# A change to a kernel

A Trainium2 kernel in raw Bass. Each change is traced through the code before it is run; then its result is given, and at the end why.

## The inputs

From the reference program:

~~~python
kernel_name = 'mk_conv_preact_d2_conv_nchw256_49dd4a'
_drawn_inputs = setup_inputs
def setup_inputs(seed: int = 0):
    np.random.seed(seed)
    _w = jnp.asarray
    def _rec_inputs():
        import jax
        import jax.numpy as jnp
        _gk = jax.random.key(seed)
        x = -0.0002023 + 1 * jax.random.normal(jax.random.fold_in(_gk, 1), (8, 256, 56, 56), jnp.float32)
        return x
    x = _rec_inputs()
    def _L0_conv_setup():
        import jax, jax.numpy as jnp
        import numpy as np
        KH, KW = (3, 3)
        PAD = 1
        STRIDE = 1
        IN_CH, OUT_CH = (256, 256)
        SPARSITY = 0.9
        key = jax.random.key(seed)
        kx, kw, km = jax.random.split(key, 3)
        x = jax.random.normal(kx, (8, IN_CH, 56, 56), dtype=jnp.float32)
        in_feats = IN_CH * KH * KW
        w_dense = jax.random.normal(kw, (OUT_CH, in_feats), dtype=jnp.float32) * 0.05
        mask = (jax.random.uniform(km, (OUT_CH, in_feats)) > SPARSITY).astype(jnp.float32)
        weight = w_dense * mask
        return {'x': x, 'weight': weight}
    _L0_conv_all = _L0_conv_setup()
    _L0_conv_in = {k: v for k, v in _L0_conv_all.items() if k in ('weight', )}
    del _L0_conv_all
    def _L1_conv_setup():
        import jax, jax.numpy as jnp
        from jax import lax
        import numpy as np
        WS = 4
        DIM = 8
        HEADS = 32
        TOT = 256
        CIN = 256
        COUT = 256
        NS = 1
        BN_EPS = 1e-05
        def _avg_pool5(x):
            s = lax.reduce_window(x, 0.0, lax.add, (1, 1, 5, 5), (1, 1, 1, 1), [(0, 0), (0, 0), (2, 2), (2, 2)])
            return s / 25.0
        key = jax.random.key(seed)
        k0, k1, k2 = jax.random.split(key, 3)
        B, H, W = (4, 192, 192)
        x = jax.random.normal(k0, (B, CIN, H, W), jnp.float32)
        qkv_w = jax.random.normal(k1, (3 * TOT, CIN), jnp.float32) * 0.02
        proj_w = jax.random.normal(k2, (COUT, TOT * (1 + NS)), jnp.float32) * 0.02
        bn_gamma = jnp.ones((COUT,), jnp.float32)
        bn_beta = jnp.zeros((COUT,), jnp.float32)
        bn_mean = jnp.zeros((COUT,), jnp.float32)
        bn_var = jnp.ones((COUT,), jnp.float32)
        return {'x': x, 'qkv_w': qkv_w, 'proj_w': proj_w, 'bn_gamma': bn_gamma, 'bn_beta': bn_beta, 'bn_mean': bn_mean, 'bn_var': bn_var}
    _L1_conv_all = _L1_conv_setup()
    _L1_conv_in = {k: v for k, v in _L1_conv_all.items() if k in ('qkv_w', 'proj_w', 'bn_gamma', 'bn_beta', 'bn_mean', 'bn_var', )}
    del _L1_conv_all
    return {
        "x": x,
        "L0_conv_weight": _L0_conv_in["weight"],
        "L1_conv_qkv_w": _L1_conv_in["qkv_w"],
        "L1_conv_proj_w": _L1_conv_in["proj_w"],
        "L1_conv_bn_gamma": _L1_conv_in["bn_gamma"],
        "L1_conv_bn_beta": _L1_conv_in["bn_beta"],
        "L1_conv_bn_mean": _L1_conv_in["bn_mean"],
        "L1_conv_bn_var": _L1_conv_in["bn_var"],
    }
def setup_inputs(seed=0):
    import zlib
    import numpy as np
    out = dict(_drawn_inputs(seed))
    spreads = {'L1_conv_bn_gamma': (1.0, 0.6),
     'L1_conv_bn_beta': (0.0, 0.1),
     'L1_conv_bn_mean': (0.0, 0.1),
     'L1_conv_bn_var': (1.0, 0.6)}
    factors = {}
    for name, (base, spread) in spreads.items():
        noise = np.random.default_rng([zlib.crc32(name.encode()), seed]).standard_normal(out[name].shape)
        drawn = base * np.exp(spread * noise) if base else spread * noise
        out[name] = jnp.asarray(drawn.astype(out[name].dtype))
    for name, factor in factors.items():
        out[name] = (out[name] * factor).astype(out[name].dtype)
    return out
~~~

## The kernel

This version passes the check below. Parts that the changes do not touch are left out, as marked.

~~~python
import numpy as np
import concourse.bass as bass
from concourse import mybir
from contextlib import ExitStack
F32 = mybir.dt.float32
F32R = mybir.dt.float32r
ALU = mybir.AluOpType
ACT = mybir.ActivationFunctionType
B, C, H, W = 8, 256, 56, 56
P = 128
KT = C // P
MT = C // P
HW = H * W
TAPS = 3
PADW = W + 2
PRODUCTS = (1, 2, 0, 3)
PARTS = ((0, 0), (0, 1), (1, 0))
PAIRS = W // 2
CONV_H = 14
CONV_CHUNKS = H // CONV_H
CONV_IN = CONV_H + 2
CONV_N = CONV_H * PAIRS
CONV_D = KT * CONV_IN * PAIRS
CONV_STEPS = CONV_CHUNKS * len(PRODUCTS)
XP_STEPS = 2 * CONV_CHUNKS - 1
TAPS_K = KT * TAPS * C
WS = 4
TOK = WS * WS
WIN_PER_ROW = W // WS
ROWS = H // WS
ROW_TOK = WIN_PER_ROW * TOK
NWIN = WIN_PER_ROW // 2
TT = NWIN * TOK
TILES = 2 * ROWS
CHUNKS = TILES // 4
CHUNK = HW // CHUNKS
DIM = 8
G = 2 * C // P
HEADS_G = P // DIM
QUADS = P // 32
HEADS_Q = 32 // DIM
KVW = QUADS * HEADS_Q * (DIM + 1)
QW = HEADS_Q * (DIM + 1)
SLOTS = NWIN + 1
GN_GROUP = C // 32
GN_EPS = 1e-5
BN_EPS = 1e-5
DEN_EPS = 1e-15
POOL_SCALE = 1.0 / 25.0
BATCHES = ((0, 3), (3, 2), (5, 2))
T_A = 4
DMA = 16
CONSTS = 9
BANK_Q = 0
BANK_TA = 1
BANK_KV = 2
BANK_S = (3, 4)
BANK_O = (5, 6, 7)
BANK_TB = 7
BANK_C = ((5, 6), (3, 4))
PLACE = {"act": ((0, 0), (0, 1), (1, 0)), "pool": ((0, 2), (0, 3)), "dve": ((1, 1), (1, 2), (1, 3))}
def build(nc, x, w_conv, w_q, w_kv, w_proj, bn, gavg, pool_m, ident, hmask, vinit, out):
    ctx = ExitStack()
    with ctx:
        def sb(name, shape, dtype=F32):
            return ctx.enter_context(nc.sbuf_tensor(name, shape, dtype))
        def sem(name):
            return ctx.enter_context(nc.semaphore(name))
# ... lines 69 to 71 left out
        wp = sb("wp", [P, G, C])
        bnp = sb("bnp", [P, 4, MT])
        gav = sb("gav", [P, P])
# ... lines 75 to 77 left out
        xs = sb("xs", [P, 2, KT, HW])
        xp = sb("xp", [P, KT, CONV_IN, PADW])
        dp = sb("dp", [P, 2, 2, CONV_D], F32R)
        st0 = sb("st0", [P, KT, CHUNKS, 6])
        st1 = sb("st1", [P, KT, 2 * CONV_CHUNKS, 6])
        mv = sb("mv", [P, KT, 2])
        dev = sb("dev", [P, 8, KT])
        gn0 = sb("gn0", [P, 2, KT])
        gn1 = sb("gn1", [P, 2, KT])
        bni = sb("bni", [P, MT])
        bns = sb("bns", [P, MT])
# ... lines 89 to 103 left out
        at = sb("at", [P, G, 2, ROW_TOK])
        yb = sb("yb", [P, MT, ROW_TOK])
        ps = ctx.enter_context(nc.psum_tensor("ps", [P, 8, 512], F32))
# ... lines 107 to 110 left out
        wouter = xp[:].rearrange("p k y x -> p (k y x)")[:, 0:TAPS_K].rearrange("p (a o) -> p a o", o=C)
        wprod = (wraw[:, :, 0, :], wsum, wraw[:, :, 1, :], wraw[:, :, 2, :])
        x_loaded = sem("x_loaded")
        w_loaded = sem("w_loaded")
        c_loaded = sem("c_loaded")
        ve_loaded = sem("ve_loaded")
        stored = sem("stored")
        conv_done = sem("conv_done")
        gsum_done = sem("gsum_done")
# ... lines 120 to 125 left out
        proj_done = sem("proj_done")
# ... lines 127 to 129 left out
        placed = {e: sem("placed_" + e) for e in PLACE}
        q_ready = sem("q_ready")
        qraw_ready = sem("qraw_ready")
        at_ready = sem("at_ready")
        y_ready = sem("y_ready")
# ... lines 135 to 138 left out
        conv_added = sem("conv_added")
# ... lines 140 to 145 left out
        gn_step = sem("gn_step")
        gn_var = sem("gn_var")
        st0_done = sem("st0_done")
        st1_done = sem("st1_done")
# ... lines 150 to 156 left out
        ao_ready = sem("ao_ready")
# ... lines 158 to 160 left out
        out_ready = sem("out_ready")
        block = ctx.enter_context(nc.Block())
        N_ACT, N_POOL, N_DVE = (len(PLACE[e]) for e in ("act", "pool", "dve"))
        def slots(eng, b, slot, last):
            slot(b * TILES - 1, b * ROWS, -1, b, 0, last)
            for t in range(4):
                slot(b * TILES + t, b * ROWS, t, b, 0, last)
            with eng.Fori(1, CHUNKS - 1) as c:
                for t in range(4):
                    slot(b * TILES + c * 4 + t, b * ROWS + c * 2, 4 + t, b, c, last)
            for i in range(TILES - 4, TILES + 3):
                slot(b * TILES + i, b * ROWS + (i // 4) * 2, i, b, i // 4, last)
        def grow(R0, i, r):
            return R0 + (r - (2 * (i // 4) if i >= 0 else 0))
        def lrow(c, i, r):
            return c * 2 + (r - (2 * (i // 4) if i >= 0 else 0))
        def xs_row(par, mt, row, n=ROW_TOK):
            return xs[:, bass.ds(par, 1), mt, bass.ds(row * ROW_TOK, n)]
        def alone(eng, value):
            value = value if isinstance(value, int) else eng.to_reg(value)
            eng.wait_ge(c_loaded, DMA)
            return value
        @block.sync
        def _(sp):
            def load_x(img):
                for kt in range(KT):
                    sp.dma_start(xs[:, bass.ds(img % 2, 1), kt, :],
                                 x[bass.ds(img, 1), kt * P:(kt + 1) * P, :].rearrange("o p n -> p o n")).then_inc(x_loaded, DMA)
            sp.dma_start(wspace[:, 0:TAPS * TAPS_K], w_conv).then_inc(w_loaded, DMA)
            load_x(0)
            for dst, src in ((gav, gavg), (bnp, bn)):
                sp.dma_start(dst[:], src).then_inc(c_loaded, DMA)
            for dst, src in ((wq, w_q), (wkv, w_kv), (wp, w_proj), (poolm, pool_m), (idn, ident), (hm, hmask)):
                sp.dma_start(dst[:], src).then_inc(c_loaded, DMA)
            sp.dma_start(ve[:], vinit).then_inc(c_loaded, DMA)
            sp.wait_ge(c_loaded, CONSTS * DMA)
            sp.wait_ge(x_loaded, KT * DMA)
            sp.wait_ge(w_ready, len(PRODUCTS))
            load_x(1)
            def slot(T, R0, i, b, c, last):
                if i + 1 < TILES:
                    par = (i + 1) % 2
                    sp.wait_ge(vp_ready, alone(sp, T + 2))
                    if i >= 0:
                        sp.wait_ge(ktv_done, alone(sp, 2 * T + 2))
                    for w in range(NWIN):
                        sp.dma_start(ve[w * TOK:(w + 1) * TOK, w].rearrange("p h c -> p (h c)"),
                                     raw[w * TOK:(w + 1) * TOK, par, C:3 * C]).then_inc(ve_loaded, DMA)
                if i % 2 == 0 and 0 <= (i - 4) // 2 < ROWS:
                    r = (i - 4) // 2
                    sp.wait_ge(out_ready, alone(sp, grow(R0, i, r) + 1))
                    row = lrow(c, i, r)
                    for mt in range(MT):
                        sp.dma_start(out[bass.ds(b, 1), mt * P:(mt + 1) * P, bass.ds(row * ROW_TOK, ROW_TOK)]
                                     .rearrange("o p n -> p o n"),
                                     xs_row(b % 2, mt, row)).then_inc(stored, DMA)
            with sp.Fori(0, B - 2) as b:
                slots(sp, b, slot, False)
                sp.wait_ge(stored, alone(sp, (b + 1) * (MT * ROWS * DMA)))
                load_x(b + 2)
            with sp.Fori(B - 2, B) as b:
                slots(sp, b, slot, False)
            sp.wait_ge(stored, B * MT * ROWS * DMA)
        @block.tensor
        def _(pe):
            def conv(img):
                with pe.Fori(0, CONV_CHUNKS) as c:
                    for kk, k in enumerate(PRODUCTS):
                        v = (img * CONV_CHUNKS + c) * len(PRODUCTS) + kk
                        pe.wait_ge(d_low, v + 1)
                        for mt in range(MT):
                            pe.wait_ge(conv_added, 2 * v + mt + 1)
                            n = 0
                            for part_w, part_d in PARTS:
                                for kt in range(KT):
                                    for dy in range(TAPS):
                                        d0 = (kt * CONV_IN + dy) * PAIRS
                                        last = nc.tensor.matmul(
                                            ps[:, BANK_C[kk % 2][mt], 0:CONV_N],
                                            wc[:, part_w, k, kt * TAPS + dy, mt * P:(mt + 1) * P],
                                            dp[:, kk % 2, part_d, d0:d0 + CONV_N],
                                            start=(n == 0), stop=(n == len(PARTS) * KT * TAPS - 1))
                                        n += 1
                            last.then_inc(conv_done, 1)
            def group_sums(n):
                for s in range(2):
                    pe.wait_ge(gn_in, 2 * n + s + 1)
                    src = mv[:, :, 0] if s == 0 else dev[:, 1, :]
                    nc.tensor.matmul(ps[:, BANK_Q, s * KT:(s + 1) * KT], gav[:], src,
                                     start=True, stop=True).then_inc(gsum_done, 1)
            def slot(T, R0, i, b, c, last_image):
                par1, par = (i + 1) % 2, i % 2
# ... lines 253 to 280 left out
                                    ps[32 * g:32 * g + 32, BANK_O[n], (w - w0) * KVW:(w - w0 + 1) * KVW],
                                    qs[:, g, rp, o:o + 2 * TOK], kvb[:, g, w, :], start=True, stop=True)
                        last.then_inc(att_done, 1)
                if i + 1 < TILES:
                    pe.wait_ge(raw_ready, T + 2)
                    nc.tensor.matmul(ps[0:TT, BANK_KV, :], poolm[:], raw[:, par1, 0:2 * C],
                                     start=True, stop=True).then_inc(pool_done, 1)
                if 0 <= i < TILES:
                    for h in range(2):
# ... lines 290 to 311 left out
                if 1 <= i <= TILES:
                    for n, (w0, w1) in enumerate(((0, T_A), (T_A, NWIN))):
                        pe.wait_ge(ao_ready, 3 * T + (n - 1))
                        if n == 0 and i >= 2:
                            pe.wait_ge(at_ready, 2 * T - 3)
                        for w in range(w0, w1):
                            last = nc.tensor.transpose(ps[:, BANK_TA if n == 0 else BANK_TB, (w - w0) * P:(w - w0 + 1) * P],
                                                       ao[:, w, :], idn[:])
                        last.then_inc(tr_done, 1)
                if i % 2 == 0 and 0 <= (i - 4) // 2 < ROWS:
                    r = (i - 4) // 2
                    pe.wait_ge(at_ready, 2 * T - 4)
                    if i == TILES and not last_image:
                        pe.wait_ge(gn_var, 2 * b + 3)
                    if i < TILES:
                        pe.wait_ge(q_ready, grow(R0, i, i // 2) + 1)
                        pe.wait_ge(qraw_ready, grow(R0, i, i // 2) + 1)
                    else:
                        pe.wait_ge(y_ready, grow(R0, i, r))
                    for mt in range(MT):
                        for g in range(G):
                            last = nc.tensor.matmul(ps[:, BANK_Q, mt * ROW_TOK:(mt + 1) * ROW_TOK],
                                                    wp[:, g, mt * P:(mt + 1) * P], at[:, g, r % 2, :],
                                                    start=(g == 0), stop=(g == G - 1))
                    last.then_inc(proj_done, 1)
                if i == TILES - 1 and not last_image:
                    pe.wait_ge(y_ready, grow(R0, i, (i - 5) // 2) + 1)
                    group_sums(2 * b + 2)
            pe.wait_ge(c_loaded, CONSTS * DMA)
            group_sums(0)
            pe.wait_ge(w_ready, len(PRODUCTS))
            conv(0)
            group_sums(1)
            with pe.Fori(0, B - 1) as b:
                slots(pe, b, slot, False)
                conv(b + 1)
                pe.wait_ge(y_ready, (b + 1) * ROWS)
                pe.wait_ge(at_ready, (b + 1) * (2 * TILES))
                group_sums(2 * b + 3)
            slots(pe, B - 1, slot, True)
        @block.scalar
        def _(act):
            def root(n):
                act.wait_ge(gn_var, n + 1)
                nc.scalar.activation(dev[:, 3, :], dev[:, 2, :], ACT.Sqrt).then_inc(root_ready, 1)
            def split(v, kk, first=False):
                act.wait_ge(d_ready, v + 1)
                if not first:
                    act.wait_ge(conv_done, 2 * v - 2)
                nc.scalar.copy(dp[:, kk % 2, 0, :], dt[kk % 2]).then_inc(d_high, 1)
            def split_rest(img):
                with act.Fori(0, CONV_CHUNKS - 1) as c:
                    for kk in range(4):
                        split(img * CONV_STEPS + c * 4 + 2 + kk, kk)
                for kk in (2, 3):
                    split(img * CONV_STEPS + CONV_STEPS - 4 + kk, kk)
            def slot(T, R0, i, b, c, last_image):
# ... lines 369 to 391 left out
                if i % 2 == 1 and i + 1 < TILES:
# ... lines 393 to 399 left out
                    if i >= 1:
                        act.wait_ge(qsum_ready, grow(R0, i, r))
                    nc.scalar.copy(qraw[:], ps[:, BANK_Q, 0:MT * ROW_TOK]).then_inc(qraw_ready, 1)
                if 1 <= i <= TILES:
                    j = i - 1
                    rp, off = (j // 2) % 2, (j % 2) * TT
                    for n, (w0, w1) in enumerate(((0, T_A), (T_A, NWIN))):
                        act.wait_ge(tr_done, 2 * T + (n - 1))
                        src = ps[:, BANK_TA if n == 0 else BANK_TB, 0:(w1 - w0) * P]
                        nc.scalar.copy(
                            at[:, :, rp, off + w0 * TOK:off + w1 * TOK].rearrange("p g (w t) -> p w g t", t=TOK),
                            src.rearrange("p (w g t) -> p w g t", g=G, t=2 * TOK)[:, :, :, 0:TOK]).then_inc(at_ready, 1)
                if i % 2 == 0 and 0 <= (i - 4) // 2 < ROWS:
                    r = (i - 4) // 2
                    act.wait_ge(proj_done, grow(R0, i, r) + 1)
                    if r >= 1:
                        act.wait_ge(out_ready, grow(R0, i, r))
                    for mt in range(MT):
                        last = nc.scalar.activation(yb[:, mt, :], ps[:, BANK_Q, mt * ROW_TOK:(mt + 1) * ROW_TOK],
                                                    ACT.Identity, bias=bns[:, mt:mt + 1], scale=bni[:, mt:mt + 1])
                    last.then_inc(y_ready, 1)
                if i == TILES and not last_image:
                    root(2 * b + 2)
                if i == TILES + 1 and not last_image:
                    for kk in range(2):
                        split((b + 1) * CONV_STEPS + kk, kk)
            act.wait_ge(bn_step, 1)
            nc.scalar.activation(bnt[:, 1, :], bnt[:, 0, :], ACT.Sqrt).then_inc(bn_ready, 1)
            act.wait_ge(w_loaded, DMA)
            for n, k in enumerate((0, 3, 1, 2)):
                if n >= 2:
# ... lines 431 to 437 left out
            act.wait_ge(bn_step, 6)
            act.wait_ge(c_loaded, CONSTS * DMA)
            with act.Fori(0, B - 1) as b:
                slots(act, b, slot, False)
                act.wait_ge(out_ready, (b + 1) * ROWS)
                act.wait_ge(qsum_ready, (b + 1) * ROWS)
                split_rest(b + 1)
                root(2 * b + 3)
            slots(act, B - 1, slot, True)
        @block.vector
        def _(dve):
            def flat(ap):
                return ap.rearrange("p o n -> p (o n)")
            def step(n, k, ins):
                ins.then_inc(gn_step, 1)
                dve.wait_ge(gn_step, 8 * n + k)
            def group_norm_start(n, stats, dst):
                for kt in range(KT):
                    last = nc.vector.bn_aggr(mv[:, kt, :], stats[:, kt, :, :].rearrange("p c s -> p (c s)"))
                last.then_inc(gn_in, 1)
                dve.wait_ge(gn_in, 2 * n + 1)
                dve.wait_ge(gsum_done, 2 * n + 1)
                step(n, 1, nc.vector.tensor_copy(dst[:, 0, :], ps[:, BANK_Q, 0:KT]))
                step(n, 2, nc.vector.tensor_tensor(dev[:, 0, :], mv[:, :, 0], dst[:, 0, :], ALU.subtract))
                step(n, 3, nc.vector.tensor_tensor(dev[:, 7, :], dev[:, 0, :], dev[:, 0, :], ALU.mult))
                nc.vector.tensor_tensor(dev[:, 1, :], dev[:, 7, :], mv[:, :, 1], ALU.add).then_inc(gn_in, 1)
                dve.wait_ge(gsum_done, 2 * n + 2)
                nc.vector.tensor_scalar(dev[:, 2, :], ps[:, BANK_Q, KT:2 * KT], GN_EPS, None,
                                        ALU.add).then_inc(gn_var, 1)
            def group_norm_end(n, dst):
                dve.wait_ge(gn_var, n + 1)
                dve.wait_ge(root_ready, n + 1)
                step(n, 4, nc.vector.reciprocal(dev[:, 4, :], dev[:, 3, :]))
                step(n, 5, nc.vector.tensor_tensor(dev[:, 5, :], dev[:, 4, :], dev[:, 2, :], ALU.mult))
                step(n, 6, nc.vector.tensor_tensor(dev[:, 6, :], dev[:, 5, :], dev[:, 3, :], ALU.add))
                step(n, 7, nc.vector.tensor_scalar(dev[:, 7, :], dev[:, 6, :], 0.5, None, ALU.mult))
                step(n, 8, nc.vector.reciprocal(dst[:, 1, :], dev[:, 7, :]))
            def stats_x(par, c):
                for kt in range(KT):
                    last = nc.vector.bn_stats(st0[:, kt, bass.ds(c, 1), :].rearrange("p o s -> p (o s)"),
                                              flat(xs[:, bass.ds(par, 1), kt, bass.ds(c * CHUNK, CHUNK)]))
                return last
            def fill_xp(par, row, rows, to):
                for kt in range(KT):
                    last = nc.vector.tensor_scalar(
                        xp[:, kt, to:to + rows, 1:W + 1],
                        xs[:, bass.ds(par, 1), kt, bass.ds(row * W, rows * W)].rearrange("p o (y x) -> p (o y) x", x=W),
                        gn0[:, 0, kt:kt + 1], gn0[:, 1, kt:kt + 1], ALU.subtract, ALU.mult)
                return last
            def first_chunk(img, par):
                nc.vector.memset(xp[:, :, 0, :], 0.0)
                fill_xp(par, 0, CONV_IN - 1, 1).then_inc(xp_ready, 1)
# ... lines 490 to 496 left out
            def product_inputs(img, c, kk, first=False):
                if kk == 0:
                    dve.wait_ge(xp_ready, alone(dve, img * XP_STEPS + c * 2 + 1))
                if not first:
                    dve.wait_ge(d_low, alone(dve, (img * CONV_CHUNKS + c) * 4 + kk - 1))
                d = [xp[:, :, :, j:j + W - 1:2].rearrange("p k y x -> p (k y) x") for j in range(4)]
                in0, in1, op = ((d[0], d[2], ALU.subtract), (d[1], d[2], ALU.add),
                                (d[2], d[1], ALU.subtract), (d[1], d[3], ALU.subtract))[PRODUCTS[kk]]
                nc.vector.tensor_tensor(dt[kk % 2].rearrange("p (y x) -> p y x", x=PAIRS),
                                        in0, in1, op).then_inc(d_ready, 1)
            def low_parts(v, kk):
                dve.wait_ge(d_high, v + 1)
                nc.vector.tensor_tensor(dp[:, kk % 2, 1, :], dt[kk % 2], dp[:, kk % 2, 0, :].bitcast(F32),
                                        ALU.subtract).then_inc(d_low, 1)
            def conv_start(img, par):
                first_chunk(img, par)
                product_inputs(img, 0, 0, first=True)
                product_inputs(img, 0, 1, first=True)
                low_parts(img * CONV_STEPS, 0)
            def conv(img):
                par = img % 2
                def chunk(c, left):
                    for kk, k in enumerate(PRODUCTS):
                        v = (img * CONV_CHUNKS + c) * 4 + kk
                        if left or kk < 3:
                            low_parts(v + 1, (kk + 1) % 4)
                        if left and kk == 2:
                            next_chunk(img, par, c, left == 1)
                        if left or kk < 2:
                            product_inputs(img, c + (kk + 2) // 4, (kk + 2) % 4)
                        for mt in range(MT):
                            dve.wait_ge(conv_done, 2 * v + mt + 1)
                            if k != PRODUCTS[0]:
                                dve.wait_ge(conv_added, 2 * v + mt + 3)
                            pair = flat(xs[:, bass.ds(par, 1), mt, bass.ds(c * (CONV_H * W), CONV_H * W)]) \
                                .rearrange("p (n e) -> p n e", e=2)
                            for e, op in {0: ((0, ALU.add),), 1: ((0, ALU.add), (1, ALU.add)),
                                          2: ((0, ALU.add), (1, ALU.subtract)), 3: ((1, ALU.subtract),)}[k]:
                                last = nc.vector.tensor_tensor(pair[:, :, e], pair[:, :, e],
                                                               ps[:, BANK_C[kk % 2][mt], 0:CONV_N], op)
                            last.then_inc(conv_added, 1)
                    for mt in range(MT):
                        dve.wait_ge(conv_added, alone(dve, 2 * v + mt + 5))
                        for half in range(2):
                            last = nc.vector.bn_stats(
                                st1[:, mt, bass.ds(2 * c + half, 1), :].rearrange("p o s -> p (o s)"),
                                flat(xs[:, bass.ds(par, 1), mt, bass.ds(c * (CONV_H * W) + half * CONV_N, CONV_N)]))
                        last.then_inc(st1_done, 1)
                with dve.Fori(0, CONV_CHUNKS - 2) as c:
                    chunk(c, 2)
                chunk(CONV_CHUNKS - 2, 1)
                chunk(CONV_CHUNKS - 1, 0)
                dve.wait_ge(st1_done, alone(dve, (img + 1) * (CONV_CHUNKS * MT)))
# ... lines 550 to 557 left out
            def slot(T, R0, i, b, c, last_image):
# ... lines 559 to 584 left out
                            ao[:, w0:w0 + nw, :].rearrange("p w (h m) -> p w h m", m=DIM), o[:, :, :, 0:DIM],
                            rcp[:, w0:w0 + nw, :].unsqueeze(3).to_broadcast([P, nw, HEADS_G, DIM]),
                            ALU.mult).then_inc(ao_ready, 1)
                if 0 <= i < TILES:
                    for h in range(2):
                        dve.wait_ge(ktv_done, 2 * T + (h + 1))
                        if i >= 1:
# ... lines 592 to 617 left out
                                            qsum[:].rearrange("p (m n) -> p m n", m=MT),
                                            POOL_SCALE, 0.0, ALU.mult, ALU.max).then_inc(qp_ready, 1)
                if not last_image:
                    if i % 4 == 1 and i < TILES:
                        if i == 1:
                            dve.wait_ge(x_loaded, (b + 2) * (KT * DMA))
                        stats_x((b + 1) % 2, c).then_inc(st0_done, 1)
                    if i == TILES - 1:
                        dve.wait_ge(st0_done, alone(dve, (b + 1) * CHUNKS))
                        group_norm_start(2 * b + 2, st0, gn0)
                    if i == TILES:
                        group_norm_end(2 * b + 2, gn0)
                        dve.wait_ge(tr_done, 2 * T)
                        conv_start(b + 1, (b + 1) % 2)
            nc.vector.memset(kvb[:], 0.0).then_inc(set_up, 1)
            nc.vector.memset(qs[:, :, :, ROW_TOK:], 0.0).then_inc(set_up, 1)
            dve.wait_ge(set_up, 2)
            dve.wait_ge(c_loaded, CONSTS * DMA)
            nc.vector.tensor_scalar(bnt[:, 0, :], bnp[:, 3, :], BN_EPS, None, ALU.add).then_inc(bn_step, 1)
            dve.wait_ge(bn_step, 1)
# ... lines 638 to 655 left out
            def w_do(n, ins):
                ins.then_inc(w_step, 1)
                dve.wait_ge(w_step, n)
# ... lines 659 to 670 left out
            nc.vector.memset(xp[:], 0.0).then_inc(set_up, 1)
            dve.wait_ge(x_loaded, KT * DMA)
            for c in range(CHUNKS):
                stats_x(0, c).then_inc(st0_done, 1)
            dve.wait_ge(st0_done, CHUNKS)
            dve.wait_ge(conv_added, 4)
            group_norm_start(0, st0, gn0)
            group_norm_end(0, gn0)
            dve.wait_ge(set_up, 3)
            conv_start(0, 0)
            conv(0)
            group_norm_start(1, st1, gn1)
            group_norm_end(1, gn1)
# ... lines 684 to 690 left out
        def _(pool):
            def slot(T, R0, i, b, c, last_image):
# ... lines 693 to 705 left out
                if i % 2 == 1 and i + 1 < TILES:
# ... lines 707 to 732 left out
                    nc.gpsimd.tensor_tensor(srow[:, :, 1:3, :],
                                            srow[:, :, 0:1, :].to_broadcast([P, MT * WIN_PER_ROW, 2, WS]),
                                            row[:, :, 3:4, :].to_broadcast([P, MT * WIN_PER_ROW, 2, WS]),
                                            ALU.add).then_inc(qsum_ready, 1)
                if i % 2 == 0 and 0 <= (i - 4) // 2 < ROWS:
                    r = (i - 4) // 2
                    pool.wait_ge(y_ready, grow(R0, i, r) + 1)
                    if i < TILES:
                        pool.wait_ge(placed["pool"], N_POOL * (T + 1))
                    for mt in range(MT):
                        xrow = xs_row(b % 2, mt, lrow(c, i, r)) \
                            .rearrange("p o (r w c) -> p (o w) r c", r=WS, c=WS)
                        last = nc.gpsimd.tensor_tensor(
                            xrow, yb[:, mt, :].rearrange("p (w r c) -> p w r c", r=WS, c=WS), xrow, ALU.add)
                    last.then_inc(out_ready, 1)
            with pool.Fori(0, B) as b:
                slots(pool, b, slot, False)
def kernel(x, L0_conv_weight, L1_conv_qkv_w, L1_conv_proj_w, L1_conv_bn_gamma, L1_conv_bn_beta,
           L1_conv_bn_mean, L1_conv_bn_var):
    import concourse.bacc as bacc
    from concourse.bass_utils import run_bass_kernel_spmd
    def channels_first(w, split):
        return np.ascontiguousarray(w.reshape((split, P) + w.shape[1:]).swapaxes(0, 1))
# ... lines 756 to 777 left out
    args = [nc.dram_tensor(n, a.shape, F32, kind="ExternalInput").ap() for n, a in arrays.items()]
    out = nc.dram_tensor("out", (B, C, H, W), F32, kind="ExternalOutput").ap()
# ... lines 780 to 783 left out
~~~

## The check

Each version is built for the chip and then run in the instruction-level simulator with its race detector on. The run must end, and the outputs must be finite and agree with the reference within bounds. A version can fail by a data race, a semaphore race, a deadlock, NaN or inf, wrong values, a read of memory that it has not written, or a refusal by the build. The simulator fills memory that was never written with NaN and refuses most reads of bytes that still belong to an earlier tile. The race detector takes semaphore waits and drains, with what follows from them, as order. Queue order serves between TensorE's matmuls and transposes, except in the row-tile case below; on another engine it does not order a compute instruction's write after an earlier compute instruction's read, whatever the distance. It also counts as data races, when nothing orders them, two engines on one PSUM bank and 32-partition quadrant, reads included; two matmuls from different row tiles of one tiling mode into one bank and quadrant; and two Pool instructions in which different Q7 cores both read or both write the same 16 partitions, the cores being counted from each operand's start partition. A wait on an engine's compute instruction covers its earlier compute instructions. Most reads of SBUF or PSUM bytes last written under another tensor's name are refused, padding included.

## Change 1, to the kernel above

~~~diff
--- before.py
+++ after.py
@@ -49,6 +49,7 @@
 POOL_SCALE = 1.0 / 25.0
 BATCHES = ((0, 3), (3, 2), (5, 2))
 T_A = 4
+HEAD = (ROWS - 2) * ROW_TOK
 DMA = 16
 CONSTS = 9
 BANK_Q = 0
@@ -57,6 +58,7 @@
 BANK_S = (3, 4)
 BANK_O = (5, 6, 7)
 BANK_TB = 7
+BANK_G, G0 = 5, 448
 BANK_C = ((5, 6), (3, 4))
 PLACE = {"act": ((0, 0), (0, 1), (1, 0)), "pool": ((0, 2), (0, 3)), "dve": ((1, 1), (1, 2), (1, 3))}
 def build(nc, x, w_conv, w_q, w_kv, w_proj, bn, gavg, pool_m, ident, hmask, vinit, out):
@@ -111,6 +113,7 @@
         wouter = xp[:].rearrange("p k y x -> p (k y x)")[:, 0:TAPS_K].rearrange("p (a o) -> p a o", o=C)
         wprod = (wraw[:, :, 0, :], wsum, wraw[:, :, 1, :], wraw[:, :, 2, :])
         x_loaded = sem("x_loaded")
+        x_tail_loaded = sem("x_tail_loaded")
         w_loaded = sem("w_loaded")
         c_loaded = sem("c_loaded")
         ve_loaded = sem("ve_loaded")
@@ -161,15 +164,19 @@
         out_ready = sem("out_ready")
         block = ctx.enter_context(nc.Block())
         N_ACT, N_POOL, N_DVE = (len(PLACE[e]) for e in ("act", "pool", "dve"))
-        def slots(eng, b, slot, last):
+        def first_slots(b, slot, last):
             slot(b * TILES - 1, b * ROWS, -1, b, 0, last)
             for t in range(4):
                 slot(b * TILES + t, b * ROWS, t, b, 0, last)
+        def later_slots(eng, b, slot, last):
             with eng.Fori(1, CHUNKS - 1) as c:
                 for t in range(4):
                     slot(b * TILES + c * 4 + t, b * ROWS + c * 2, 4 + t, b, c, last)
-            for i in range(TILES - 4, TILES + 3):
+            for i in range(TILES - 4, TILES + 1):
                 slot(b * TILES + i, b * ROWS + (i // 4) * 2, i, b, i // 4, last)
+        def slots(eng, b, slot, last):
+            first_slots(b, slot, last)
+            later_slots(eng, b, slot, last)
         def grow(R0, i, r):
             return R0 + (r - (2 * (i // 4) if i >= 0 else 0))
         def lrow(c, i, r):
@@ -182,12 +189,20 @@
             return value
         @block.sync
         def _(sp):
-            def load_x(img):
+            def load_x(img, part):
+                lo, hi, loaded = ((0, HEAD, x_loaded), (HEAD, HW, x_tail_loaded))[part]
                 for kt in range(KT):
-                    sp.dma_start(xs[:, bass.ds(img % 2, 1), kt, :],
-                                 x[bass.ds(img, 1), kt * P:(kt + 1) * P, :].rearrange("o p n -> p o n")).then_inc(x_loaded, DMA)
+                    sp.dma_start(xs[:, bass.ds(img % 2, 1), kt, lo:hi],
+                                 x[bass.ds(img, 1), kt * P:(kt + 1) * P, lo:hi].rearrange("o p n -> p o n")).then_inc(loaded, DMA)
+            def store_row(b, n, row):
+                sp.wait_ge(out_ready, alone(sp, n + 1))
+                for mt in range(MT):
+                    sp.dma_start(out[bass.ds(b, 1), mt * P:(mt + 1) * P, bass.ds(row * ROW_TOK, ROW_TOK)]
+                                 .rearrange("o p n -> p o n"),
+                                 xs_row(b % 2, mt, row)).then_inc(stored, DMA)
             sp.dma_start(wspace[:, 0:TAPS * TAPS_K], w_conv).then_inc(w_loaded, DMA)
-            load_x(0)
+            load_x(0, 0)
+            load_x(0, 1)
             for dst, src in ((gav, gavg), (bnp, bn)):
                 sp.dma_start(dst[:], src).then_inc(c_loaded, DMA)
             for dst, src in ((wq, w_q), (wkv, w_kv), (wp, w_proj), (poolm, pool_m), (idn, ident), (hm, hmask)):
@@ -195,8 +210,10 @@
             sp.dma_start(ve[:], vinit).then_inc(c_loaded, DMA)
             sp.wait_ge(c_loaded, CONSTS * DMA)
             sp.wait_ge(x_loaded, KT * DMA)
+            sp.wait_ge(x_tail_loaded, KT * DMA)
             sp.wait_ge(w_ready, len(PRODUCTS))
-            load_x(1)
+            load_x(1, 0)
+            load_x(1, 1)
             def slot(T, R0, i, b, c, last):
                 if i + 1 < TILES:
                     par = (i + 1) % 2
@@ -206,20 +223,25 @@
                     for w in range(NWIN):
                         sp.dma_start(ve[w * TOK:(w + 1) * TOK, w].rearrange("p h c -> p (h c)"),
                                      raw[w * TOK:(w + 1) * TOK, par, C:3 * C]).then_inc(ve_loaded, DMA)
-                if i % 2 == 0 and 0 <= (i - 4) // 2 < ROWS:
+                if i % 2 == 0 and 0 <= (i - 4) // 2 < ROWS - 2:
                     r = (i - 4) // 2
-                    sp.wait_ge(out_ready, alone(sp, grow(R0, i, r) + 1))
-                    row = lrow(c, i, r)
-                    for mt in range(MT):
-                        sp.dma_start(out[bass.ds(b, 1), mt * P:(mt + 1) * P, bass.ds(row * ROW_TOK, ROW_TOK)]
-                                     .rearrange("o p n -> p o n"),
-                                     xs_row(b % 2, mt, row)).then_inc(stored, DMA)
+                    store_row(b, grow(R0, i, r), lrow(c, i, r))
+            def last_rows(b):
+                for row in (ROWS - 2, ROWS - 1):
+                    store_row(b, b * ROWS + row, row)
+            first_slots(0, slot, False)
             with sp.Fori(0, B - 2) as b:
-                slots(sp, b, slot, False)
+                later_slots(sp, b, slot, False)
+                sp.wait_ge(stored, alone(sp, (b * ROWS + ROWS - 2) * (MT * DMA)))
+                load_x(b + 2, 0)
+                last_rows(b)
+                first_slots(b + 1, slot, False)
                 sp.wait_ge(stored, alone(sp, (b + 1) * (MT * ROWS * DMA)))
-                load_x(b + 2)
-            with sp.Fori(B - 2, B) as b:
-                slots(sp, b, slot, False)
+                load_x(b + 2, 1)
+            later_slots(sp, B - 2, slot, False)
+            last_rows(B - 2)
+            slots(sp, B - 1, slot, True)
+            last_rows(B - 1)
             sp.wait_ge(stored, B * MT * ROWS * DMA)
         @block.tensor
         def _(pe):
@@ -242,11 +264,11 @@
                                             start=(n == 0), stop=(n == len(PARTS) * KT * TAPS - 1))
                                         n += 1
                             last.then_inc(conv_done, 1)
-            def group_sums(n):
-                for s in range(2):
+            def group_sums(n, steps=(0, 1)):
+                for s in steps:
                     pe.wait_ge(gn_in, 2 * n + s + 1)
                     src = mv[:, :, 0] if s == 0 else dev[:, 1, :]
-                    nc.tensor.matmul(ps[:, BANK_Q, s * KT:(s + 1) * KT], gav[:], src,
+                    nc.tensor.matmul(ps[:, BANK_G, G0 + s * KT:G0 + (s + 1) * KT], gav[:], src,
                                      start=True, stop=True).then_inc(gsum_done, 1)
             def slot(T, R0, i, b, c, last_image):
                 par1, par = (i + 1) % 2, i % 2
@@ -318,25 +340,26 @@
                             last = nc.tensor.transpose(ps[:, BANK_TA if n == 0 else BANK_TB, (w - w0) * P:(w - w0 + 1) * P],
                                                        ao[:, w, :], idn[:])
                         last.then_inc(tr_done, 1)
-                if i % 2 == 0 and 0 <= (i - 4) // 2 < ROWS:
+                if i % 2 == 0 and 0 <= (i - 4) // 2 < ROWS - 2:
                     r = (i - 4) // 2
                     pe.wait_ge(at_ready, 2 * T - 4)
-                    if i == TILES and not last_image:
-                        pe.wait_ge(gn_var, 2 * b + 3)
                     if i < TILES:
                         pe.wait_ge(q_ready, grow(R0, i, i // 2) + 1)
                         pe.wait_ge(qraw_ready, grow(R0, i, i // 2) + 1)
-                    else:
-                        pe.wait_ge(y_ready, grow(R0, i, r))
-                    for mt in range(MT):
-                        for g in range(G):
-                            last = nc.tensor.matmul(ps[:, BANK_Q, mt * ROW_TOK:(mt + 1) * ROW_TOK],
-                                                    wp[:, g, mt * P:(mt + 1) * P], at[:, g, r % 2, :],
-                                                    start=(g == 0), stop=(g == G - 1))
-                    last.then_inc(proj_done, 1)
-                if i == TILES - 1 and not last_image:
-                    pe.wait_ge(y_ready, grow(R0, i, (i - 5) // 2) + 1)
-                    group_sums(2 * b + 2)
+                    project(r % 2)
+                if not last_image and i in (TILES - 3, TILES - 2):
+                    group_sums(2 * b + 2, (i - (TILES - 3),))
+            def project(rp):
+                for mt in range(MT):
+                    for g in range(G):
+                        last = nc.tensor.matmul(ps[:, BANK_Q, mt * ROW_TOK:(mt + 1) * ROW_TOK],
+                                                wp[:, g, mt * P:(mt + 1) * P], at[:, g, rp, :],
+                                                start=(g == 0), stop=(g == G - 1))
+                last.then_inc(proj_done, 1)
+            def last_row(b, row):
+                pe.wait_ge(at_ready, (b + 1) * (2 * TILES))
+                pe.wait_ge(y_ready, b * ROWS + row)
+                project(row % 2)
             pe.wait_ge(c_loaded, CONSTS * DMA)
             group_sums(0)
             pe.wait_ge(w_ready, len(PRODUCTS))
@@ -345,10 +368,13 @@
             with pe.Fori(0, B - 1) as b:
                 slots(pe, b, slot, False)
                 conv(b + 1)
+                last_row(b, ROWS - 2)
+                group_sums(2 * b + 3)
+                last_row(b, ROWS - 1)
                 pe.wait_ge(y_ready, (b + 1) * ROWS)
-                pe.wait_ge(at_ready, (b + 1) * (2 * TILES))
-                group_sums(2 * b + 3)
             slots(pe, B - 1, slot, True)
+            last_row(B - 1, ROWS - 2)
+            last_row(B - 1, ROWS - 1)
         @block.scalar
         def _(act):
             def root(n):
@@ -400,6 +426,8 @@
                     if i >= 1:
                         act.wait_ge(qsum_ready, grow(R0, i, r))
                     nc.scalar.copy(qraw[:], ps[:, BANK_Q, 0:MT * ROW_TOK]).then_inc(qraw_ready, 1)
+                if i == TILES and not last_image:
+                    split((b + 1) * CONV_STEPS, 0)
                 if 1 <= i <= TILES:
                     j = i - 1
                     rp, off = (j // 2) % 2, (j % 2) * TT
@@ -409,20 +437,19 @@
                         nc.scalar.copy(
                             at[:, :, rp, off + w0 * TOK:off + w1 * TOK].rearrange("p g (w t) -> p w g t", t=TOK),
                             src.rearrange("p (w g t) -> p w g t", g=G, t=2 * TOK)[:, :, :, 0:TOK]).then_inc(at_ready, 1)
-                if i % 2 == 0 and 0 <= (i - 4) // 2 < ROWS:
+                if i % 2 == 0 and 0 <= (i - 4) // 2 < ROWS - 2:
                     r = (i - 4) // 2
-                    act.wait_ge(proj_done, grow(R0, i, r) + 1)
-                    if r >= 1:
-                        act.wait_ge(out_ready, grow(R0, i, r))
-                    for mt in range(MT):
-                        last = nc.scalar.activation(yb[:, mt, :], ps[:, BANK_Q, mt * ROW_TOK:(mt + 1) * ROW_TOK],
-                                                    ACT.Identity, bias=bns[:, mt:mt + 1], scale=bni[:, mt:mt + 1])
-                    last.then_inc(y_ready, 1)
-                if i == TILES and not last_image:
+                    batch_norm(grow(R0, i, r), first=(r == 0))
+                if i == TILES - 2 and not last_image:
                     root(2 * b + 2)
-                if i == TILES + 1 and not last_image:
-                    for kk in range(2):
-                        split((b + 1) * CONV_STEPS + kk, kk)
+            def batch_norm(n, first=False):
+                act.wait_ge(proj_done, n + 1)
+                if not first:
+                    act.wait_ge(out_ready, n)
+                for mt in range(MT):
+                    last = nc.scalar.activation(yb[:, mt, :], ps[:, BANK_Q, mt * ROW_TOK:(mt + 1) * ROW_TOK],
+                                                ACT.Identity, bias=bns[:, mt:mt + 1], scale=bni[:, mt:mt + 1])
+                last.then_inc(y_ready, 1)
             act.wait_ge(bn_step, 1)
             nc.scalar.activation(bnt[:, 1, :], bnt[:, 0, :], ACT.Sqrt).then_inc(bn_ready, 1)
             act.wait_ge(w_loaded, DMA)
@@ -439,11 +466,16 @@
             act.wait_ge(c_loaded, CONSTS * DMA)
             with act.Fori(0, B - 1) as b:
                 slots(act, b, slot, False)
-                act.wait_ge(out_ready, (b + 1) * ROWS)
+                split((b + 1) * CONV_STEPS + 1, 1)
                 act.wait_ge(qsum_ready, (b + 1) * ROWS)
                 split_rest(b + 1)
+                batch_norm(b * ROWS + ROWS - 2)
                 root(2 * b + 3)
+                batch_norm(b * ROWS + ROWS - 1)
+                act.wait_ge(out_ready, (b + 1) * ROWS)
             slots(act, B - 1, slot, True)
+            batch_norm(B * ROWS - 2)
+            batch_norm(B * ROWS - 1)
         @block.vector
         def _(dve):
             def flat(ap):
@@ -452,17 +484,23 @@
                 ins.then_inc(gn_step, 1)
                 dve.wait_ge(gn_step, 8 * n + k)
             def group_norm_start(n, stats, dst):
+                channel_stats(n, stats)
+                group_means(n, dst)
+                group_variances(n)
+            def channel_stats(n, stats):
                 for kt in range(KT):
                     last = nc.vector.bn_aggr(mv[:, kt, :], stats[:, kt, :, :].rearrange("p c s -> p (c s)"))
                 last.then_inc(gn_in, 1)
+            def group_means(n, dst):
                 dve.wait_ge(gn_in, 2 * n + 1)
                 dve.wait_ge(gsum_done, 2 * n + 1)
-                step(n, 1, nc.vector.tensor_copy(dst[:, 0, :], ps[:, BANK_Q, 0:KT]))
+                step(n, 1, nc.vector.tensor_copy(dst[:, 0, :], ps[:, BANK_G, G0:G0 + KT]))
                 step(n, 2, nc.vector.tensor_tensor(dev[:, 0, :], mv[:, :, 0], dst[:, 0, :], ALU.subtract))
                 step(n, 3, nc.vector.tensor_tensor(dev[:, 7, :], dev[:, 0, :], dev[:, 0, :], ALU.mult))
                 nc.vector.tensor_tensor(dev[:, 1, :], dev[:, 7, :], mv[:, :, 1], ALU.add).then_inc(gn_in, 1)
+            def group_variances(n):
                 dve.wait_ge(gsum_done, 2 * n + 2)
-                nc.vector.tensor_scalar(dev[:, 2, :], ps[:, BANK_Q, KT:2 * KT], GN_EPS, None,
+                nc.vector.tensor_scalar(dev[:, 2, :], ps[:, BANK_G, G0 + KT:G0 + 2 * KT], GN_EPS, None,
                                         ALU.add).then_inc(gn_var, 1)
             def group_norm_end(n, dst):
                 dve.wait_ge(gn_var, n + 1)
@@ -508,11 +546,6 @@
                 dve.wait_ge(d_high, v + 1)
                 nc.vector.tensor_tensor(dp[:, kk % 2, 1, :], dt[kk % 2], dp[:, kk % 2, 0, :].bitcast(F32),
                                         ALU.subtract).then_inc(d_low, 1)
-            def conv_start(img, par):
-                first_chunk(img, par)
-                product_inputs(img, 0, 0, first=True)
-                product_inputs(img, 0, 1, first=True)
-                low_parts(img * CONV_STEPS, 0)
             def conv(img):
                 par = img % 2
                 def chunk(c, left):
@@ -535,13 +568,14 @@
                                 last = nc.vector.tensor_tensor(pair[:, :, e], pair[:, :, e],
                                                                ps[:, BANK_C[kk % 2][mt], 0:CONV_N], op)
                             last.then_inc(conv_added, 1)
-                    for mt in range(MT):
-                        dve.wait_ge(conv_added, alone(dve, 2 * v + mt + 5))
-                        for half in range(2):
-                            last = nc.vector.bn_stats(
-                                st1[:, mt, bass.ds(2 * c + half, 1), :].rearrange("p o s -> p (o s)"),
-                                flat(xs[:, bass.ds(par, 1), mt, bass.ds(c * (CONV_H * W) + half * CONV_N, CONV_N)]))
-                        last.then_inc(st1_done, 1)
+                            if k == PRODUCTS[-1]:
+                                dve.wait_ge(conv_added, alone(dve, 2 * v + mt + 5))
+                                for half in range(2):
+                                    last = nc.vector.bn_stats(
+                                        st1[:, mt, bass.ds(2 * c + half, 1), :].rearrange("p o s -> p (o s)"),
+                                        flat(xs[:, bass.ds(par, 1), mt,
+                                                bass.ds(c * (CONV_H * W) + half * CONV_N, CONV_N)]))
+                                last.then_inc(st1_done, 1)
                 with dve.Fori(0, CONV_CHUNKS - 2) as c:
                     chunk(c, 2)
                 chunk(CONV_CHUNKS - 2, 1)
@@ -618,17 +652,27 @@
                                             qsum[:].rearrange("p (m n) -> p m n", m=MT),
                                             POOL_SCALE, 0.0, ALU.mult, ALU.max).then_inc(qp_ready, 1)
                 if not last_image:
-                    if i % 4 == 1 and i < TILES:
+                    if (i % 4 == 1 and i < TILES - 4) or i == TILES - 4:
                         if i == 1:
                             dve.wait_ge(x_loaded, (b + 2) * (KT * DMA))
+                        if i == TILES - 4:
+                            dve.wait_ge(x_tail_loaded, (b + 2) * (KT * DMA))
                         stats_x((b + 1) % 2, c).then_inc(st0_done, 1)
+                    if i == TILES - 4:
+                        dve.wait_ge(st0_done, alone(dve, (b + 2) * CHUNKS))
+                        channel_stats(2 * b + 2, st0)
+                    if i == TILES - 3:
+                        group_means(2 * b + 2, gn0)
+                    if i == TILES - 2:
+                        group_variances(2 * b + 2)
                     if i == TILES - 1:
-                        dve.wait_ge(st0_done, alone(dve, (b + 1) * CHUNKS))
-                        group_norm_start(2 * b + 2, st0, gn0)
+                        group_norm_end(2 * b + 2, gn0)
+                        first_chunk(b + 1, (b + 1) % 2)
+                        product_inputs(b + 1, 0, 0, first=True)
                     if i == TILES:
-                        group_norm_end(2 * b + 2, gn0)
+                        low_parts((b + 1) * CONV_STEPS, 0)
                         dve.wait_ge(tr_done, 2 * T)
-                        conv_start(b + 1, (b + 1) % 2)
+                        product_inputs(b + 1, 0, 1, first=True)
             nc.vector.memset(kvb[:], 0.0).then_inc(set_up, 1)
             nc.vector.memset(qs[:, :, :, ROW_TOK:], 0.0).then_inc(set_up, 1)
             dve.wait_ge(set_up, 2)
@@ -671,13 +715,18 @@
             nc.vector.memset(xp[:], 0.0).then_inc(set_up, 1)
             dve.wait_ge(x_loaded, KT * DMA)
             for c in range(CHUNKS):
+                if c == CHUNKS - 1:
+                    dve.wait_ge(x_tail_loaded, KT * DMA)
                 stats_x(0, c).then_inc(st0_done, 1)
             dve.wait_ge(st0_done, CHUNKS)
             dve.wait_ge(conv_added, 4)
             group_norm_start(0, st0, gn0)
             group_norm_end(0, gn0)
             dve.wait_ge(set_up, 3)
-            conv_start(0, 0)
+            first_chunk(0, 0)
+            product_inputs(0, 0, 0, first=True)
+            product_inputs(0, 0, 1, first=True)
+            low_parts(0, 0)
             conv(0)
             group_norm_start(1, st1, gn1)
             group_norm_end(1, gn1)
@@ -734,19 +783,22 @@
                                             srow[:, :, 0:1, :].to_broadcast([P, MT * WIN_PER_ROW, 2, WS]),
                                             row[:, :, 3:4, :].to_broadcast([P, MT * WIN_PER_ROW, 2, WS]),
                                             ALU.add).then_inc(qsum_ready, 1)
-                if i % 2 == 0 and 0 <= (i - 4) // 2 < ROWS:
+                if i % 2 == 0 and 0 <= (i - 4) // 2 < ROWS - 2:
                     r = (i - 4) // 2
-                    pool.wait_ge(y_ready, grow(R0, i, r) + 1)
-                    if i < TILES:
-                        pool.wait_ge(placed["pool"], N_POOL * (T + 1))
-                    for mt in range(MT):
-                        xrow = xs_row(b % 2, mt, lrow(c, i, r)) \
-                            .rearrange("p o (r w c) -> p (o w) r c", r=WS, c=WS)
-                        last = nc.gpsimd.tensor_tensor(
-                            xrow, yb[:, mt, :].rearrange("p (w r c) -> p w r c", r=WS, c=WS), xrow, ALU.add)
-                    last.then_inc(out_ready, 1)
+                    pool.wait_ge(placed["pool"], N_POOL * (T + 1 if i < TILES else T))
+                    add_row(b, grow(R0, i, r), lrow(c, i, r))
+            def add_row(b, n, row):
+                pool.wait_ge(y_ready, n + 1)
+                for mt in range(MT):
+                    xrow = xs_row(b % 2, mt, row).rearrange("p o (r w c) -> p (o w) r c", r=WS, c=WS)
+                    last = nc.gpsimd.tensor_tensor(
+                        xrow, yb[:, mt, :].rearrange("p (w r c) -> p w r c", r=WS, c=WS), xrow, ALU.add)
+                last.then_inc(out_ready, 1)
             with pool.Fori(0, B) as b:
                 slots(pool, b, slot, False)
+                pool.wait_ge(placed["pool"], (b + 1) * (N_POOL * TILES))
+                for row in (ROWS - 2, ROWS - 1):
+                    add_row(b, b * ROWS + row, row)
 def kernel(x, L0_conv_weight, L1_conv_qkv_w, L1_conv_proj_w, L1_conv_bn_gamma, L1_conv_bn_beta,
            L1_conv_bn_mean, L1_conv_bn_var):
     import concourse.bacc as bacc
~~~

### Trace

1. Hunks in order.
- `HEAD` = 12·224 = 2688; `BANK_G, G0` = 5, 448; new semaphore `x_tail_loaded`.
- `slots` is split and ends at i = TILES = 28, no longer 30.
- SP: `load_x` is split into head and tail; rows 12 and 13 go to `last_rows`; the loop is rotated.
- PE: `group_sums` writes bank 5, columns 448..451, with s=0 at i=25 and s=1 at i=26; rows 12 and 13 are projected after `conv(b+1)`.
- ACT: `split` 0 goes ahead of the `at` copies at i=28, `root` to i=26, `split` 1 after the slots; `batch_norm` of rows 12 and 13 follows `split_rest`.
- DVE: the group norm is spread over i=24..27; `conv_start` is spread over i=27 and 28; `bn_stats` moves into the mt loop; the `st0_done` target changes; tail waits are added.
- Pool: the `placed` wait changes; `add_row` for rows 12 and 13 follows the slots.

2. Constants: ROWS=14, TILES=28, CHUNKS=7, CHUNK=448, KVW=144. In-slot rows are 0..11, at i=4..26. Chunks 0..5 cover 0..2687, the head, and chunk 6 is the tail. At b=0 the wait at i=24 is `x_tail_loaded` ≥ 2·32 = 64, the total of images 0 and 1. The next tail load comes an iteration later, so this closes.

3. `st0_done`: the prologue gives 7. For b=0 the stats run at i=1, in-loop i=5 for c=1..5, and i=24 with c=6, which totals 14 = (b+2)·7. The old target (b+1)·7 is smaller. The new one equals the full count and so covers the last `bn_stats`.

4. SP reload of `xs`. At b=0 the head load waits for `stored` ≥ 12·32 = 384, which is everything issued so far. Rows 0..11 are exactly the head, and Pool's writes to them precede the stores through `out_ready`. The tail load waits for 448 before any store of image 1 is issued, since `first_slots` ends at i=3. Both waits are full totals.

5. Bank 5 against the attention outputs. `BANK_O[0]` = 5 takes windows 0..2, columns 0..431, so no bytes are shared with 448..451. The Trainium skill (PSUM — Partial Sum Buffer) states that two engines on one bank and quadrant collide even on disjoint columns, so order is required. From `pe.wait_ge(ao_ready, 3 * T + (n - 1))`, slot i handles tile i−1, and DVE gives three increments per tile, up to 3T. The count 3T−2 is batch 0, the reader of bank 5.
- PE s=0 at the end of slot 25 follows `ao_ready` ≥ 3T−1, which covers DVE's batch-0 read in that slot.
- `group_means` (DVE, end of slot 25) waits for `gsum_done`. Can PE's attention matmul into bank 5 in slot 26 overlap its `tensor_copy`? The matmul's waits are in the left-out lines 253 to 280.
- s=1 at the end of slot 26 waits for `gn_in` 2n+2, which follows the copy, and for `ao_ready` of slot 26.
- `group_variances` reads bank 5 at the end of DVE slot 26, while PE runs on into slot 27. The wait that guards its next bank-5 write is in the same left-out lines.
The printed lines neither close nor open these two overlaps.

6. Bank 5 around the convolution. `conv(b+1)` waits for `d_low` v+1, which `low_parts` gives at DVE i=28, after that slot's reads of banks 5, 6 and 7 in program order. The check lets a wait on an engine's compute instruction cover its earlier compute instructions. `group_sums(2b+3)` waits for `gn_in`, from `bn_aggr` after every conv add, and s=1 waits for the increment after the copy. Closed by `gn_in`.

7. Cycle test at the tail of an image, b=0.
- PE slot 25 needs `gn_in` 5 from DVE slot 24; DVE slot 25 needs `gsum_done` 5; PE slot 26 needs `gn_in` 6; DVE slot 26 needs `gsum_done` 6. Each producer stands earlier in its stream.
- ACT `root(2)` at i=26 needs `gn_var` 3 from the end of DVE slot 26. PE's projection at 26 precedes its `group_sums` and needs only earlier ACT work.
- ACT `split(16, 0)` at i=28 needs `d_ready` 17 (DVE slot 27) and `conv_done` 30 (from `conv(0)`).
- DVE slot 28 needs `d_high` 17 and then `tr_done` 56. PE's transposes at 28 wait for `at_ready` 53 from ACT slot 27.
No cycle appears.

8. Cycle test after the convolution.
- PE `last_row(0, 12)` needs `at_ready` 56 and `y_ready` 12, both given in the slots.
- ACT `batch_norm(12)` needs `proj_done` 13 and `out_ready` 12.
- `root(3)` needs PE's `group_sums(3)`, which comes before `last_row(0, 13)`.
- `last_row(0, 13)` needs `y_ready` 13; `batch_norm(13)` needs `out_ready` 13 from Pool's `add_row`, which needs `y_ready` 13.
The chain resolves, and for b=7 it runs the same way with 110 and 111.

9. Bank Q and `yb`. Each projection waits for the previous `batch_norm` through `y_ready`. `pe.wait_ge(y_ready, (b + 1) * ROWS)` precedes the next image's writes. The `out_ready` wait before `batch_norm(first=True)` is kept at the end of the loop body. `gn_var` is dropped from PE because the sums left bank Q.

10. `at` stays live longer. Rows 12 and 13 sit in rp 0 and 1, written at i=25..28 and read after the convolution. Row 12's copy at i=25 follows ACT's `batch_norm` of row 10 at i=24, and row 13's at i=27 follows row 11's at i=26. The next image overwrites `at` only after `batch_norm(13)`, which waited for `proj_done` 14. Those waits hold.

11. `dt` timing. `dt` is defined in left-out lines. The wait `tr_done` ≥ 2T now guards only `dt[1]`, and `dt[0]` is written at i=27. The ACT wait `out_ready` ≥ (b+1)·ROWS before `split_rest` is removed, although `yb` and `at` are used after the convolution. Which tensors `dt` shares bytes with is not printed. `dp`, `xp` and `yb` are separate allocations. `split` 0's write to `dp` is guarded by `conv_done` 2v−2. DVE's earlier `low_parts` reads are covered by `d_ready`.

12. Small buffers. `mv` is rewritten at i=24; its PE reader, `group_sums(2b+1)`, was awaited through `gsum_done`. `dev[:, 7]` is written at step 3 and read by the `gn_in` add as before. The moved `bn_stats` waits for `conv_added` 2v+mt+5, the increment just issued given the offset of 4. `gn_step` keeps its order 1..8.

13. Pool. The last in-slot row is at i=26 < TILES, so the wait is N_POOL·(T+1) as before. The new wait 2·28·(b+1) is the per-image total implied by that formula at T=27. Pool writes rows 12 and 13 in `xs[b%2]`, and the convolution of image b+1 uses the other parity.

14. Weighing. No printed line yields a certain fault: counts are full totals, no cycle was found, and no operand or sizeable allocation is new. The possible faults are both data races: DVE's reads of bank 5 in `group_means` and `group_variances` against PE's next attention write, and the early `dt[0]` write. Both rest on left-out lines. The riskiest access that can be decided from print is PE's `group_sums` write into bank 5, closed by `pe.wait_ge(ao_ready, 3 * T + (n - 1))` and `pe.wait_ge(gn_in, 2 * n + s + 1)`. The forecast is a pass, with a bank-5 race as the likeliest alternative.

Verdict before the run: it passes the check (chance of passing: 57 in 100).

### Result

The version failed with a data race.

~~~text
PsumBankConflict: PSUM bank conflict (core 0): PE WRITE(ps) and the earlier DVE READ(ps) both use PSUM bank 5, partitions 0-31, and nothing orders them: the earlier instruction is DVE instruction #664 and engine PE is only synchronized with DVE instructions through #663.
Prior Instruction I-6227 : DVE TensorCopy wait:S[gsum_done]>=R[DVE_tmp_6223] out=[dt.float32@gn0_set:[[4, 128], [1, 2]]] in=[dt.float32@ps_set+3008:[[4096, 128], [1, 2]]]  update:S[gn_step]++1
Current Instruction I-2271 :  PE Matmult wait:S[ao_ready]>=R[PE_tmp_2268] out=[dt.float32@ps_set+2560:[[4096, 32], [1, 144]]] in=[dt.float32@kvb_set:[[4032, 128], [1, 144]], dt.float32@qs_set+112:[[1920, 128], [1, 32]]] start_tensor_calc=True stop_tensor_calc=True tile_size=(128, 32) tile_position=(0, 0) 
~~~

## Trying a fix

Step 5 found this fault: DVE #664 is the `group_means` copy from bank 5, while PE, ordered only through #663, writes windows 0 onwards there under `ao_ready`. PE needs `gn_in` 4b+6 before slot 26, and for `group_variances`, `gn_var` 2b+3 before slot 27.

~~~diff
--- before.py
+++ after.py
@@ -350,4 +350,8 @@
                 if not last_image and i in (TILES - 3, TILES - 2):
                     group_sums(2 * b + 2, (i - (TILES - 3),))
+                    if i == TILES - 3:
+                        pe.wait_ge(gn_in, 4 * b + 6)
+                    else:
+                        pe.wait_ge(gn_var, 2 * b + 3)
             def project(rp):
                 for mt in range(MT):
~~~

At b=0, `gn_in` 6 follows the copy and `gn_var` 3 is the variance read itself, so no attention write in slots 26 or 27 can meet either read. Both increments come from DVE's same slot, after sums PE has already issued, so no cycle is expected. The remaining risk is a hidden later fault, likely around the early `dt[0]` write or the removed `out_ready` wait, whose storage is not printed. A pass is more likely than not. Chance of passing: 72 in 100.

The patched version passed the check.

With the two waits in place the check no longer reports the conflict, and it found no second fault; the patched version was not run on a chip. The patch cures the fault and keeps the sums in bank 5. Because a wait holds the whole PE queue, PE's later matmuls in other banks are held too. By the printed code, a wait on `gn_step` ≥ `8 * (2 * b + 2) + 1` would already cover the copy; it was not run. Neither of the patch's two waits was tested alone.

## Why change 1 failed

The check and the Trainium skill (PSUM — Partial Sum Buffer) give the rule: two engines on one bank and quadrant collide even on disjoint columns, reads included. A chip would be harmed if they overlap, with `PSUM_COLLISION` and possibly wrong group means (not run). Before the change the sums lay in `BANK_Q`, and `pe.wait_ge(gn_var, 2 * b + 3)` stood before the next projection there.

The trace in hindsight. Step 5 asked the right question, then ended with "The printed lines neither close nor open these two overlaps", and step 14 forecast a pass. That assumed an unseen, unchanged wait would cover a read that the change had just added. The diff was enough to lean the other way: `group_means` sits at the end of DVE's slot, its increments go only to `gn_step` and `gn_in`, and no hunk adds a PE wait on either before the next attention matmuls.

Step 9's "`gn_var` is dropped from PE because the sums left bank Q" missed that bank 5 needed an equivalent guard. At the in-slot projections themselves the printed waits are on `at_ready`, `q_ready` and `qraw_ready`. Step 14 cited waits that guard PE's `group_sums` write, not DVE's read. The `group_variances` read shows the same gap in the printed lines, but the attention matmuls' own waits are left out, so a race there is inferred; the run did not report it, and the patched version guards it. The early `dt[0]` write, step 14's other candidate, is unchanged in the patched version, which passed.

To carry over. When a small result moves into spare columns of a PSUM bank that another stage uses in the same quadrants, check both directions: the new write after the old readers, and the old writer's next matmul after the new read. If the diff drops the wait that guarded the old bank and adds none for the new one, treat the race as likely until some other wait is found that orders the two.
